# A change to a kernel

A Trainium2 kernel in Tile for eight cores. Each change is traced through the code before it is run; then its result is given, and at the end why.

## The inputs

From the reference program:

~~~python
kernel_name = 'mk_cond_seq_d2_seqx_r4_c0307a'
~~~

The reference program's inputs, by name, type and shape, before any split over the cores:

~~~text
x: bfloat16 [64, 64, 288]
cond_1152: bfloat16 [64, 288]
L0_cond_w_qkv: bfloat16 [288, 864]
L0_cond_b_qkv: bfloat16 [864]
L0_cond_w_proj: bfloat16 [288, 288]
L0_cond_b_proj: bfloat16 [288]
L0_cond_w_fc1: bfloat16 [288, 1152]
L0_cond_b_fc1: bfloat16 [1152]
L0_cond_w_fc2: bfloat16 [1152, 288]
L0_cond_b_fc2: bfloat16 [288]
L0_cond_w_ada: bfloat16 [288, 1728]
L0_cond_b_ada: bfloat16 [1728]
L1_cond_w_adaln: bfloat16 [288, 1728]
L1_cond_b_adaln: bfloat16 [1728]
L1_cond_w_qkv: bfloat16 [288, 864]
L1_cond_b_qkv: bfloat16 [864]
L1_cond_w_proj: bfloat16 [288, 288]
L1_cond_b_proj: bfloat16 [288]
L1_cond_w_gate: bfloat16 [288, 4]
L1_cond_w1: bfloat16 [4, 288, 1152]
L1_cond_b1: bfloat16 [4, 1152]
L1_cond_w2: bfloat16 [4, 1152, 288]
L1_cond_b2: bfloat16 [4, 288]
~~~

## The kernel

This version passes the check below.

~~~python
import concourse.bass as bass
import concourse.tile as tile
from concourse import mybir
from concourse.masks import make_identity
from concourse.kernels.custom_comms.mesh import tile_mesh_allgather_device
BF = mybir.dt.bfloat16
HF = mybir.dt.float16
F32 = mybir.dt.float32
AL = mybir.AluOpType
AF = mybir.ActivationFunctionType
X = mybir.AxisListType.X
PSUM = bass.MemoryType.PSUM
EXP_SET = "natural_log_exp_and_others"
C, NH, HD, HID, NE = 288, 16, 18, 1152, 4
SHARD = ("core_a", "core_b", "hbm")
def input_shard_spec():
    return {"x": (SHARD, None, None), "cond_1152": (SHARD, None)}
def kernel(tc, ins, outs):
    nc = tc.nc
    V, A, G, T, S = nc.vector, nc.scalar, nc.gpsimd, nc.tensor, nc.sync
    out = outs[0]
    pools = []
    def pool(name, bufs=1, **k):
        p = tc.tile_pool(name=name, bufs=bufs, **k)
        pools.append(p)
        return p.__enter__()
    cst = pool("cst")
    wk = pool("wk", 2)
    stg = pool("stg", 1)
    pa = pool("pa", 4, space=PSUM)
    ph = pool("ph", 2, space=PSUM)
    py = pool("py", 2, space=PSUM)
    def att(shape, dt=F32):
        return pa.tile(shape, dt, name="att", tag="att")
    c_sb = cst.tile([8, C], BF, name="c_sb")
    x_in = [cst.tile([128, 2, C], BF, name=f"x_in{h}") for h in range(2)]
    xv = ins["x"].rearrange("(h t b) n c -> h (b n) t c", h=2, t=2)
    S.dma_start(out=c_sb[:], in_=ins["cond_1152"][:, :])
    S.dma_start(out=x_in[0][:], in_=xv[0])
    def wload(key, n, bias=None, src=None, cols=None):
        if n == 6 * C:
            t = stg.tile([97, 3, n], BF, name="ada", tag="big")
        elif n == 2 * C:
            t = stg.tile([97, 3, n], BF, name="qks", tag="qks")
        else:
            t = cst.tile([97, 3, n], BF, name="w_" + key)
        s = ins[key] if src is None else src
        return t, s, (ins[bias][:] if isinstance(bias, str) else bias)
    def wfetch(t, s, b, lo=None, hi=None):
        v = s.rearrange("(k p) n -> p k n", p=96)
        if lo is None:
            S.dma_start(out=t[0:96], in_=v)
            if b is not None:
                S.dma_start(out=t[96:97, 2, :], in_=b.unsqueeze(0))
        else:
            S.dma_start(out=t[0:96, :, lo:hi], in_=v[:, :, lo:hi])
    L = [dict(), dict()]
    nm = [dict(ada="L0_cond_w_ada", bada="L0_cond_b_ada", qkv="L0_cond_w_qkv", bqkv="L0_cond_b_qkv", pr="L0_cond_w_proj", bpr="L0_cond_b_proj"),
          dict(ada="L1_cond_w_adaln", bada="L1_cond_b_adaln", qkv="L1_cond_w_qkv", bqkv="L1_cond_b_qkv", pr="L1_cond_w_proj", bpr="L1_cond_b_proj")]
    for l in range(2):
        n = nm[l]
        ada = wload(n["ada"], 6 * C, n["bada"])
        bq = ins[n["bqkv"]]
        qks = wload(n["qkv"], 2 * C, bq[0:2 * C], src=ins[n["qkv"]][:, 0:2 * C])
        vw = wload(n["qkv"], C, bq[2 * C:3 * C], src=ins[n["qkv"]][:, 2 * C:3 * C])
        pr = wload(n["pr"], C, n["bpr"])
        if l == 0:
            S.dma_start(out=ada[0][96:97, 2, :], in_=ada[2].unsqueeze(0))
            wfetch(*ada, lo=0, hi=2 * C)
            wfetch(*qks)
            wfetch(*vw)
            wfetch(*ada, lo=2 * C, hi=6 * C)
            S.dma_start(out=x_in[1][:], in_=xv[1])
        else:
            wfetch(*ada)
            wfetch(*qks)
            wfetch(*vw)
        wfetch(*pr)
        L[l].update(ada=ada[0], qks=qks[0], vw=vw[0], pr=pr[0])
        if l == 0:
            w1 = wload("L0_cond_w_fc1", HID, "L0_cond_b_fc1")
            wfetch(*w1)
            w2 = cst.tile([128, 9, C], BF, name="w2_0")
            S.dma_start(out=w2[:], in_=ins["L0_cond_w_fc2"].rearrange("(k p) n -> p k n", p=128))
            b2 = cst.tile([1, C], BF, name="b2_0")
            S.dma_start(out=b2[:], in_=ins["L0_cond_b_fc2"][:].unsqueeze(0))
            L[0].update(w1=[w1[0]], w2=[w2], b2=b2)
        else:
            wg = wload("L1_cond_w_gate", NE)
            wfetch(*wg)
            b2 = cst.tile([NE, C], BF, name="b2_1")
            S.dma_start(out=b2[:], in_=ins["L1_cond_b2"][:, :])
            L[1].update(wg=wg[0], b2=b2, w1=[], w2=[])
            for e in range(NE):
                t = cst.tile([97, 3, HID], BF, name=f"w1_{e}")
                wfetch(t, ins["L1_cond_w1"][e], ins["L1_cond_b1"][e])
                w2 = cst.tile([128, 9, C], BF, name=f"w2_1{e}")
                S.dma_start(out=w2[:], in_=ins["L1_cond_w2"][e].rearrange("(k p) n -> p k n", p=128))
                L[1]["w1"].append(t)
                L[1]["w2"].append(w2)
    ident = cst.tile([128, 128], BF, name="ident")
    make_identity(nc, ident[:])
    idh = cst.tile([128, 128], HF, name="idh")
    V.tensor_copy(idh[:], ident[:])
    eps = cst.tile([128, 1], F32, name="eps")
    G.memset(eps[:], 1e-6)
    ones = cst.tile([1, 128], BF, name="ones")
    G.memset(ones[:], 1.0)
    selm = cst.tile([128, 4], F32, name="selm")
    V.tensor_reduce(selm[:], ident[:].rearrange("p (j c) -> p c j", c=32)[:, 0:4, :], axis=X, op=AL.add)
    sel = cst.tile([128, 4, 64], BF, name="sel")
    V.tensor_scalar(sel[:], selm[:].unsqueeze(2).to_broadcast([128, 4, 64]), -1.0, None, op0=AL.mult)
    tri = cst.tile([128, NE, NE], F32, name="tri")
    G.memset(tri[:], 0.0)
    for e in range(1, NE):
        G.memset(tri[:, e, 0:e], 1.0)
    A.preload_act_table_set(EXP_SET)
    es = cst.tile([8, C], F32, name="es")
    A.activation(es[:], c_sb[:], AF.Exp, scale=-1.0)
    V.tensor_scalar(es[:], es[:], 1.0, None, op0=AL.add)
    V.reciprocal(es[:], es[:])
    sc = cst.tile([8, C + 1], HF, name="sc")
    G.memset(sc[:, C:C + 1], 1.0)
    V.tensor_tensor(sc[:, 0:C], es[:], c_sb[:], op=AL.mult)
    sT_p = att([97, 3, 8], HF)
    for k in range(3):
        T.transpose(sT_p[:, k, :], sc[:, 96 * k:96 * k + 97], idh[0:8, 0:8])
    sT = cst.tile([97, 3, 8], HF, name="sT")
    V.tensor_copy(sT[:], sT_p[:])
    sTb = []
    for h in range(2):
        b = cst.tile([97, 3, 256], HF, name=f"sTb{h}")
        V.tensor_copy(b[:].rearrange("p k (b n) -> p k b n", n=64), sT_p[:, :, 4 * h:4 * h + 4].unsqueeze(3).to_broadcast([97, 3, 4, 64]))
        sTb.append(b)
    for l in range(2):
        wp = cst.tile([97, 3, 32, 32], BF, name=f"wqk{l}")
        G.memset(wp[:], 0.0)
        for k in range(3):
            r = 96 + (k == 2)
            G.tensor_copy(wp[0:r, k, :, 0:HD], L[l]["qks"][0:r, k, :].rearrange("p (a b) -> p a b", b=HD))
        L[l]["wqk"] = wp
    KR = [96, 96, 97]
    mods = [[cst.tile([128, 2, 6, C], HF, name=f"mods{l}{h}") for h in range(2)] for l in range(2)]
    def mm3(o, lhs, rhs, start=True):
        for k in range(3):
            T.matmul(o, lhs(k), rhs(k), start=start and k == 0, stop=k == 2)
    def ada_first(h):
        for t in range(2):
            b0 = (2 * h + t) * 2
            for i in range(2):
                p = att([128, C])
                mm3(p[:], lambda k: sTb[h][0:KR[k], k, 128 * t:128 * t + 128],
                    lambda k: L[0]["ada"][0:KR[k], k, C * i:C * i + C])
                if i == 0:
                    A.copy(mods[0][h][:, t, 0, :], p[:])
                else:
                    V.tensor_scalar(mods[0][h][:, t, 1, :], p[:], 1.0, None, op0=AL.add)
    def ada_rest(l):
        lo = 2 if l == 0 else 0
        sb = cst.tile([8, 6, C], HF, name=f"ada{l}")
        for i in range(lo, 6):
            p = att([8, C])
            mm3(p[:], lambda k: sT[0:KR[k], k, :], lambda k: L[l]["ada"][0:KR[k], k, C * i:C * i + C])
            if i in (1, 4):
                V.tensor_scalar(sb[:, i, :], p[:], 1.0, None, op0=AL.add)
            else:
                A.copy(sb[:, i, :], p[:])
        d = nc.dram_tensor(f"ada_d{l}", [8, 6 - lo, C], HF)
        S.dma_start(out=d[:, :, :], in_=sb[:, lo:6, :])
        dv = d[:, :, :].rearrange("(h t b) i c -> h b t i c", h=2, t=2)
        for h in range(2):
            for b in range(2):
                S.dma_start(out=mods[l][h][64 * b:64 * b + 64, :, lo:6, :],
                            in_=dv[h, b].unsqueeze(0).to_broadcast([64, 2, 6 - lo, C]))
    xr = [cst.tile([128, 2, C], F32, name=f"xr{h}") for h in range(2)]
    xm = [[cst.tile([128, 2, C + 1], HF, name=f"xm{h}{i}") for i in range(2)] for h in range(2)]
    ob = [cst.tile([128, 2, C + 1], HF, name=f"ob{h}") for h in range(2)]
    v19 = [cst.tile([128, 2, NH, HD + 1], HF, name=f"v19{h}") for h in range(2)]
    mx = [cst.tile([128, 2, 4, 32], BF, name=f"mx{h}") for h in range(2)]
    for h in range(2):
        for i in range(2):
            G.memset(xm[h][i][:, :, C:C + 1], 1.0)
        G.memset(ob[h][:, :, C:C + 1], 1.0)
        G.memset(v19[h][:, :, :, HD:HD + 1], 1.0)
        G.memset(mx[h][:], 0.0)
    def transpose_half(src, name):
        p = att([97, 3, 256], HF)
        for t in range(2):
            for k in range(3):
                T.transpose(p[:, k, 128 * t:128 * t + 128], src[:, t, 96 * k:96 * k + 97], idh[:])
        d = wk.tile([97, 3, 256], HF, name=name, tag=name)
        V.tensor_copy(d[:], p[:])
        return d
    def layernorm(l, h, x, i):
        st = wk.tile([128, 2, 6], F32, name="st")
        mv = wk.tile([128, 2, 2], F32, name="mv")
        for t in range(2):
            V.bn_stats(st[:, t, :], x[:, t, :])
            V.bn_aggr(mv[:, t, :], st[:, t:t + 1, :])
        rs = wk.tile([128, 2], F32, name="rs")
        A.activation(rs[:], mv[:, :, 1], AF.Ln, bias=eps[:])
        A.activation(rs[:], rs[:], AF.Exp, scale=-0.5)
        m = xm[h][0 if i == 0 else 1]
        for t in range(2):
            V.tensor_scalar(m[:, t, 0:C], x[:, t, :], mv[:, t, 0:1], rs[:, t:t + 1], op0=AL.subtract, op1=AL.mult)
        V.tensor_tensor(m[:, :, 0:C], m[:, :, 0:C], mods[l][h][:, :, i + 1, :], op=AL.mult)
        V.tensor_tensor(m[:, :, 0:C], m[:, :, 0:C], mods[l][h][:, :, i, :], op=AL.add)
        return transpose_half(m, "hT")
    def attention(l, h):
        W = L[l]
        A.preload_act_table_set(EXP_SET)
        x = x_in[h] if l == 0 else xr[h]
        hT = layernorm(l, h, x, 0)
        yield
        qk = wk.tile([128, 8, 256], HF, name="qk")
        for c2 in range(4):
            p = att([128, 2, 256])
            for c in range(2):
                ch = 2 * c2 + c
                for k in range(3):
                    lhs = W["wqk"][0:KR[k], k, 4 * ch:4 * ch + 4, :]
                    T.matmul(p[:, c, :], lhs, hT[0:KR[k], k, :], start=(k == 0), stop=(k == 2))
            A.copy(qk[:, 2 * c2:2 * c2 + 2, :], p[:])
        for t in range(2):
            p = att([128, NH, HD])
            mm3(p[:], lambda k: hT[0:KR[k], k, 128 * t:128 * t + 128], lambda k: W["vw"][0:KR[k], k, :])
            A.copy(v19[h][:, t, :, 0:HD], p[:])
        yield
        m = mx[h]
        for j in range(4):
            p = att([128, 2, 4, 64])
            for t in range(2):
                for c in range(4):
                    for g in range(2):
                        s = slice(128 * t + 64 * g, 128 * t + 64 * g + 64)
                        T.matmul(p[64 * g:64 * g + 64, t, c, :], qk[32 * j:32 * j + HD, c, s],
                                 qk[32 * j:32 * j + HD, 4 + c, s], start=True, stop=True,
                                 tile_position=(32 * j, 64 * g))
            V.tensor_reduce(m[:, :, j, 0:4], p[:], axis=X, op=AL.max)
        p = att([128, 256])
        for t in range(2):
            T.matmul(p[:, 128 * t:128 * t + 128], m[:, t, :, :], ident[:], start=True, stop=True)
        mT = wk.tile([128, 256], BF, name="mT")
        V.tensor_copy(mT[:], p[:])
        yield
        pT = wk.tile([128, 4, 2, 4, 64], HF, name="pT")
        for j in range(4):
            p = att([128, 2, 4, 64])
            for t in range(2):
                for c in range(4):
                    for g in range(2):
                        s = slice(128 * t + 64 * g, 128 * t + 64 * g + 64)
                        o = p[64 * g:64 * g + 64, t, c, :]
                        T.matmul(o, qk[32 * j:32 * j + HD, 4 + c, s], qk[32 * j:32 * j + HD, c, s],
                                 start=True, stop=False, tile_position=(32 * j, 64 * g))
                        T.matmul(o, sel[32 * j:32 * j + 4, c, :], mT[32 * j:32 * j + 4, s],
                                 start=False, stop=True, tile_position=(32 * j, 64 * g))
            A.activation(pT[:, j], p[:], AF.Exp, scale=float(HD) ** -0.5)
        yield
        o = ob[h]
        for t in range(2):
            p = att([128, NH, HD + 1])
            for hh in range(NH):
                c, j = hh // 4, hh % 4
                for g in range(2):
                    r = slice(64 * g, 64 * g + 64)
                    T.matmul(p[r, hh, :], pT[r, j, t, c, :], v19[h][r, t, hh, :], start=True, stop=True,
                             tile_position=(64 * g, 64 * g))
            rd = wk.tile([128, NH], F32, name="rd")
            V.reciprocal(rd[:], p[:, :, HD])
            V.tensor_tensor(o[:, t, 0:C].rearrange("p (a b) -> p a b", b=HD), p[:, :, 0:HD],
                            rd[:].unsqueeze(2).to_broadcast([128, NH, HD]), op=AL.mult)
        oT = transpose_half(o, "oT")
        yield
        for t in range(2):
            p = att([128, C])
            mm3(p[:], lambda k: oT[0:KR[k], k, 128 * t:128 * t + 128], lambda k: W["pr"][0:KR[k], k, :])
            tmp = wk.tile([128, C], F32, name="tmp", tag="tmp")
            V.tensor_tensor(tmp[:], p[:], mods[l][h][:, t, 2, :], op=AL.mult)
            V.tensor_tensor(xr[h][:, t, :], tmp[:], x[:, t, :], op=AL.add)
        h2T = layernorm(l, h, xr[h], 3)
        L[l][f"h2T{h}"] = h2T
        yield
    def ffn(l, h, e, fin, pre=None):
        W = L[l]
        h2T = L[l][f"h2T{h}"]
        hid = wk.tile([128, 9, 256], BF, name="hid")
        for m2 in range(5):
            n = 2 if m2 < 4 else 1
            p = ph.tile([128, 2, 256], F32, name="hp", tag="hp")
            for c in range(n):
                mch = 2 * m2 + c
                mm3(p[:, c, :], lambda k: W["w1"][e][0:KR[k], k, 128 * mch:128 * mch + 128], lambda k: h2T[0:KR[k], k, :])
            A.activation(hid[:, 2 * m2:2 * m2 + n, :], p[:, 0:n, :], AF.Gelu_apprx_tanh)
            yield
        for t in range(2):
            p = py.tile([128, C], F32, name="yp", tag="yp")
            for mch in range(9):
                T.matmul(p[:], hid[:, mch, 128 * t:128 * t + 128], W["w2"][e][:, mch, :], start=(mch == 0),
                         stop=(mch == 8 and pre is None))
            if pre is not None:
                T.matmul(p[:], ones[:], pre[:], start=False, stop=True)
            fin(t, p)
            yield
    def ffn0(h):
        def fin(t, p):
            tmp = wk.tile([128, C], F32, name="tmpf", tag="tmp")
            V.tensor_tensor(tmp[:], p[:], mods[0][h][:, t, 5, :], op=AL.mult)
            G.tensor_tensor(xr[h][:, t, :], tmp[:], xr[h][:, t, :], op=AL.add)
        yield from ffn(0, h, 0, fin, pre=L[0]["b2"])
    osb = cst.tile([128, 4, C], BF, name="osb")
    def moe(h):
        W = L[1]
        h2T = W[f"h2T{h}"]
        lg_p = py.tile([128, 2, NE], F32, name="yp", tag="yp")
        for t in range(2):
            mm3(lg_p[:, t, :], lambda k: h2T[0:96, k, 128 * t:128 * t + 128], lambda k: W["wg"][0:96, k, :])
        lg = wk.tile([128, 2, NE], F32, name="lg")
        V.tensor_copy(lg[:], lg_p[:])
        la = lg[:].unsqueeze(2).to_broadcast([128, 2, NE, NE])
        lb = lg[:].unsqueeze(3).to_broadcast([128, 2, NE, NE])
        gt = wk.tile([128, 2, NE, NE], F32, name="gt")
        eq = wk.tile([128, 2, NE, NE], F32, name="eq")
        V.tensor_tensor(gt[:], la, lb, op=AL.is_gt)
        V.tensor_tensor(eq[:], la, lb, op=AL.is_equal)
        V.tensor_tensor(eq[:], eq[:], tri[:].unsqueeze(1).to_broadcast([128, 2, NE, NE]), op=AL.mult)
        V.tensor_tensor(gt[:], gt[:], eq[:], op=AL.add)
        rk = wk.tile([128, 2, NE], F32, name="rk")
        V.tensor_reduce(rk[:], gt[:], axis=X, op=AL.add)
        ml = wk.tile([128, 2], F32, name="ml")
        V.tensor_reduce(ml[:], lg[:], axis=X, op=AL.max)
        V.tensor_tensor(lg[:], lg[:], ml[:].unsqueeze(2).to_broadcast([128, 2, NE]), op=AL.subtract)
        ex = wk.tile([128, 2, NE], F32, name="ex")
        A.activation(ex[:], lg[:], AF.Exp)
        V.tensor_scalar(rk[:], rk[:], 2.0, None, op0=AL.is_lt)
        V.tensor_tensor(ex[:], ex[:], rk[:], op=AL.mult)
        V.tensor_reduce(ml[:], ex[:], axis=X, op=AL.add)
        V.reciprocal(ml[:], ml[:])
        cw = wk.tile([128, 2, NE], F32, name="cw")
        V.tensor_tensor(cw[:], ex[:], ml[:].unsqueeze(2).to_broadcast([128, 2, NE]), op=AL.mult)
        cwb = wk.tile([128, 2, NE], BF, name="cwb")
        V.tensor_copy(cwb[:], cw[:])
        cT_p = py.tile([NE, 2, 128], BF, name="yp", tag="yp")
        for t in range(2):
            T.transpose(cT_p[:, t, :], cwb[:, t, :], ident[:])
        cT = wk.tile([NE, 2, 128], BF, name="cT")
        V.tensor_copy(cT[:], cT_p[:])
        acc = wk.tile([128, 2, C], F32, name="acc")
        for t in range(2):
            p = py.tile([128, C], F32, name="yp", tag="yp")
            T.matmul(p[:], cT[:, t, :], W["b2"][:], start=True, stop=True)
            V.tensor_copy(acc[:, t, :], p[:])
        yield
        for e in range(NE):
            def fin(t, p, e=e):
                if e < NE - 1:
                    V.scalar_tensor_tensor(acc[:, t, :], p[:], cw[:, t, e:e + 1], acc[:, t, :], op0=AL.mult, op1=AL.add)
                if e == NE - 2:
                    tmp = wk.tile([128, C], F32, name="tmpm", tag="tmp")
                    G.tensor_tensor(tmp[:], acc[:, t, :], mods[1][h][:, t, 5, :], op=AL.mult)
                    G.tensor_tensor(xr[h][:, t, :], tmp[:], xr[h][:, t, :], op=AL.add)
                if e == NE - 1:
                    tmp = wk.tile([128, C], F32, name="tmpl", tag="tmp")
                    V.scalar_tensor_tensor(tmp[:], p[:], cw[:, t, e:e + 1], mods[1][h][:, t, 5, :], op0=AL.mult, op1=AL.mult)
                    V.tensor_tensor(osb[:, 2 * h + t, :], tmp[:], xr[h][:, t, :], op=AL.add)
            yield from ffn(1, h, e, fin)
    def run(*gens):
        live = list(gens)
        while live:
            for g in list(live):
                try:
                    next(g)
                except StopIteration:
                    live.remove(g)
    def seq(*gens):
        for g in gens:
            yield from g
    ada_first(0)
    at00 = attention(0, 0)
    next(at00)
    next(at00)
    ada_rest(0)
    run(at00)
    ada_first(1)
    ada_rest(1)
    run(attention(0, 1))
    run(ffn0(0))
    run(attention(1, 0))
    run(ffn0(1))
    run(attention(1, 1))
    run(moe(0))
    run(moe(1))
    every = stg.tile([128, 8, 4 * C], BF, name="every", tag="big")
    tile_mesh_allgather_device(tc, every[:], osb[:].rearrange("p a b -> p (a b)"), "R P F -> S P R F", replica_groups=[list(range(8))])
    ov = out.rearrange("(r q b) n c -> (b n) r q c", r=8, q=4)
    S.dma_start(out=ov, in_=every[:].rearrange("p r (q c) -> p r q c", q=4))
    for p in reversed(pools):
        p.__exit__(None, None, None)
~~~

## The check

Each version is built for the chip and then run in the instruction-level simulator with its race detector on. The run must end, and the outputs must be finite and agree with the reference within bounds. A version can fail by a data race, a semaphore race, a deadlock, NaN or inf, wrong values, a read of memory that it has not written, or a refusal by the build. The simulator fills memory that was never written with NaN and refuses most reads of bytes that still belong to an earlier tile. Tile gives a tile its slot at its first write; tiles of one tag take their slots in the order in which the code first writes them, while other ready work may be reordered; a deadlock over slots is found when the kernel is built.

## Change 1, to the kernel above

~~~diff
--- before.py
+++ after.py
@@ -5,6 +5,7 @@
 from concourse.kernels.custom_comms.mesh import tile_mesh_allgather_device
 BF = mybir.dt.bfloat16
 HF = mybir.dt.float16
+I32 = mybir.dt.int32
 F32 = mybir.dt.float32
 AL = mybir.AluOpType
 AF = mybir.ActivationFunctionType
@@ -57,47 +58,56 @@
     L = [dict(), dict()]
     nm = [dict(ada="L0_cond_w_ada", bada="L0_cond_b_ada", qkv="L0_cond_w_qkv", bqkv="L0_cond_b_qkv", pr="L0_cond_w_proj", bpr="L0_cond_b_proj"),
           dict(ada="L1_cond_w_adaln", bada="L1_cond_b_adaln", qkv="L1_cond_w_qkv", bqkv="L1_cond_b_qkv", pr="L1_cond_w_proj", bpr="L1_cond_b_proj")]
-    for l in range(2):
+    def load_attn(l):
         n = nm[l]
         ada = wload(n["ada"], 6 * C, n["bada"])
         bq = ins[n["bqkv"]]
         qks = wload(n["qkv"], 2 * C, bq[0:2 * C], src=ins[n["qkv"]][:, 0:2 * C])
         vw = wload(n["qkv"], C, bq[2 * C:3 * C], src=ins[n["qkv"]][:, 2 * C:3 * C])
         pr = wload(n["pr"], C, n["bpr"])
+        S.dma_start(out=ada[0][96:97, 2, :], in_=ada[2].unsqueeze(0))
         if l == 0:
-            S.dma_start(out=ada[0][96:97, 2, :], in_=ada[2].unsqueeze(0))
             wfetch(*ada, lo=0, hi=2 * C)
             wfetch(*qks)
             wfetch(*vw)
+            S.dma_start(out=x_in[1][:], in_=xv[1])
             wfetch(*ada, lo=2 * C, hi=6 * C)
-            S.dma_start(out=x_in[1][:], in_=xv[1])
         else:
-            wfetch(*ada)
+            wfetch(ada[0], ada[1], None)
             wfetch(*qks)
             wfetch(*vw)
         wfetch(*pr)
         L[l].update(ada=ada[0], qks=qks[0], vw=vw[0], pr=pr[0])
-        if l == 0:
-            w1 = wload("L0_cond_w_fc1", HID, "L0_cond_b_fc1")
-            wfetch(*w1)
-            w2 = cst.tile([128, 9, C], BF, name="w2_0")
-            S.dma_start(out=w2[:], in_=ins["L0_cond_w_fc2"].rearrange("(k p) n -> p k n", p=128))
-            b2 = cst.tile([1, C], BF, name="b2_0")
-            S.dma_start(out=b2[:], in_=ins["L0_cond_b_fc2"][:].unsqueeze(0))
-            L[0].update(w1=[w1[0]], w2=[w2], b2=b2)
-        else:
-            wg = wload("L1_cond_w_gate", NE)
-            wfetch(*wg)
-            b2 = cst.tile([NE, C], BF, name="b2_1")
-            S.dma_start(out=b2[:], in_=ins["L1_cond_b2"][:, :])
-            L[1].update(wg=wg[0], b2=b2, w1=[], w2=[])
-            for e in range(NE):
-                t = cst.tile([97, 3, HID], BF, name=f"w1_{e}")
-                wfetch(t, ins["L1_cond_w1"][e], ins["L1_cond_b1"][e])
-                w2 = cst.tile([128, 9, C], BF, name=f"w2_1{e}")
-                S.dma_start(out=w2[:], in_=ins["L1_cond_w2"][e].rearrange("(k p) n -> p k n", p=128))
-                L[1]["w1"].append(t)
-                L[1]["w2"].append(w2)
+        wp = cst.tile([97, 3, 32, 32], BF, name=f"wqk{l}")
+        G.memset(wp[:], 0.0)
+        for k in range(3):
+            r = 96 + (k == 2)
+            G.tensor_copy(wp[0:r, k, :, 0:HD], qks[0][0:r, k, :].rearrange("p (a b) -> p a b", b=HD))
+        L[l]["wqk"] = wp
+    def load_ffn0():
+        w1 = wload("L0_cond_w_fc1", HID, "L0_cond_b_fc1")
+        wfetch(*w1)
+        w2 = cst.tile([128, 9, C], BF, name="w2_0")
+        S.dma_start(out=w2[:], in_=ins["L0_cond_w_fc2"].rearrange("(k p) n -> p k n", p=128))
+        b2 = cst.tile([1, C], BF, name="b2_0")
+        S.dma_start(out=b2[:], in_=ins["L0_cond_b_fc2"][:].unsqueeze(0))
+        L[0].update(w1=[w1[0]], w2=[w2], b2=b2)
+    def load_moe():
+        wg = wload("L1_cond_w_gate", NE)
+        wfetch(*wg)
+        b2 = cst.tile([NE, C], BF, name="b2_1")
+        S.dma_start(out=b2[:], in_=ins["L1_cond_b2"][:, :])
+        L[1].update(wg=wg[0], b2=b2, w1=[], w2=[])
+        for e in range(NE):
+            t = cst.tile([97, 3, HID], BF, name=f"w1_{e}")
+            wfetch(t, ins["L1_cond_w1"][e], ins["L1_cond_b1"][e])
+            w2 = cst.tile([128, 9, C], BF, name=f"w2_1{e}")
+            S.dma_start(out=w2[:], in_=ins["L1_cond_w2"][e].rearrange("(k p) n -> p k n", p=128))
+            L[1]["w1"].append(t)
+            L[1]["w2"].append(w2)
+    man = tc.manual_schedule(engines={mybir.EngineType.Activation, mybir.EngineType.SP})
+    man.__enter__()
+    load_attn(0)
     ident = cst.tile([128, 128], BF, name="ident")
     make_identity(nc, ident[:])
     idh = cst.tile([128, 128], HF, name="idh")
@@ -132,13 +142,6 @@
         b = cst.tile([97, 3, 256], HF, name=f"sTb{h}")
         V.tensor_copy(b[:].rearrange("p k (b n) -> p k b n", n=64), sT_p[:, :, 4 * h:4 * h + 4].unsqueeze(3).to_broadcast([97, 3, 4, 64]))
         sTb.append(b)
-    for l in range(2):
-        wp = cst.tile([97, 3, 32, 32], BF, name=f"wqk{l}")
-        G.memset(wp[:], 0.0)
-        for k in range(3):
-            r = 96 + (k == 2)
-            G.tensor_copy(wp[0:r, k, :, 0:HD], L[l]["qks"][0:r, k, :].rearrange("p (a b) -> p a b", b=HD))
-        L[l]["wqk"] = wp
     KR = [96, 96, 97]
     mods = [[cst.tile([128, 2, 6, C], HF, name=f"mods{l}{h}") for h in range(2)] for l in range(2)]
     def mm3(o, lhs, rhs, start=True):
@@ -164,7 +167,7 @@
             if i in (1, 4):
                 V.tensor_scalar(sb[:, i, :], p[:], 1.0, None, op0=AL.add)
             else:
-                A.copy(sb[:, i, :], p[:])
+                V.tensor_copy(sb[:, i, :], p[:])
         d = nc.dram_tensor(f"ada_d{l}", [8, 6 - lo, C], HF)
         S.dma_start(out=d[:, :, :], in_=sb[:, lo:6, :])
         dv = d[:, :, :].rearrange("(h t b) i c -> h b t i c", h=2, t=2)
@@ -198,8 +201,18 @@
             V.bn_stats(st[:, t, :], x[:, t, :])
             V.bn_aggr(mv[:, t, :], st[:, t:t + 1, :])
         rs = wk.tile([128, 2], F32, name="rs")
-        A.activation(rs[:], mv[:, :, 1], AF.Ln, bias=eps[:])
-        A.activation(rs[:], rs[:], AF.Exp, scale=-0.5)
+        if l == 0 and i == 0:
+            A.activation(rs[:], mv[:, :, 1], AF.Ln, bias=eps[:])
+            A.activation(rs[:], rs[:], AF.Exp, scale=-0.5)
+        else:
+            ve = wk.tile([128, 2], F32, name="ve")
+            ya = wk.tile([128, 2], F32, name="ya")
+            V.tensor_scalar(ve[:], mv[:, :, 1], 1e-6, None, op0=AL.add)
+            V.tensor_scalar(rs[:].bitcast(I32), ve[:].bitcast(I32), -0.5, 1597463007.0, op0=AL.mult, op1=AL.add)
+            for _ in range(2):
+                V.scalar_tensor_tensor(ya[:], rs[:], -0.5, rs[:], op0=AL.mult, op1=AL.mult)
+                V.tensor_tensor(ya[:], ya[:], ve[:], op=AL.mult)
+                V.scalar_tensor_tensor(rs[:], ya[:], 1.5, rs[:], op0=AL.add, op1=AL.mult)
         m = xm[h][0 if i == 0 else 1]
         for t in range(2):
             V.tensor_scalar(m[:, t, 0:C], x[:, t, :], mv[:, t, 0:1], rs[:, t:t + 1], op0=AL.subtract, op1=AL.mult)
@@ -208,7 +221,6 @@
         return transpose_half(m, "hT")
     def attention(l, h):
         W = L[l]
-        A.preload_act_table_set(EXP_SET)
         x = x_in[h] if l == 0 else xr[h]
         hT = layernorm(l, h, x, 0)
         yield
@@ -227,16 +239,17 @@
             A.copy(v19[h][:, t, :, 0:HD], p[:])
         yield
         m = mx[h]
+        ps = [att([128, 2, 4, 64]) for j in range(4)]
+        for t in range(2):
+            for c in range(4):
+                for g in range(2):
+                    s = slice(128 * t + 64 * g, 128 * t + 64 * g + 64)
+                    for j in range(4):
+                        r = slice(32 * j, 32 * j + HD)
+                        T.matmul(ps[j][64 * g:64 * g + 64, t, c, :], qk[r, c, s], qk[r, 4 + c, s], start=True, stop=True,
+                                 tile_position=(32 * j, 64 * g))
         for j in range(4):
-            p = att([128, 2, 4, 64])
-            for t in range(2):
-                for c in range(4):
-                    for g in range(2):
-                        s = slice(128 * t + 64 * g, 128 * t + 64 * g + 64)
-                        T.matmul(p[64 * g:64 * g + 64, t, c, :], qk[32 * j:32 * j + HD, c, s],
-                                 qk[32 * j:32 * j + HD, 4 + c, s], start=True, stop=True,
-                                 tile_position=(32 * j, 64 * g))
-            V.tensor_reduce(m[:, :, j, 0:4], p[:], axis=X, op=AL.max)
+            V.tensor_reduce(m[:, :, j, 0:4], ps[j][:], axis=X, op=AL.max)
         p = att([128, 256])
         for t in range(2):
             T.matmul(p[:, 128 * t:128 * t + 128], m[:, t, :, :], ident[:], start=True, stop=True)
@@ -244,18 +257,24 @@
         V.tensor_copy(mT[:], p[:])
         yield
         pT = wk.tile([128, 4, 2, 4, 64], HF, name="pT")
-        for j in range(4):
-            p = att([128, 2, 4, 64])
-            for t in range(2):
-                for c in range(4):
+        ps = [att([128, 2, 4, 64]) for j in range(4)]
+        for t in range(2):
+            for c in range(4):
+                for i in range(2):
                     for g in range(2):
                         s = slice(128 * t + 64 * g, 128 * t + 64 * g + 64)
-                        o = p[64 * g:64 * g + 64, t, c, :]
-                        T.matmul(o, qk[32 * j:32 * j + HD, 4 + c, s], qk[32 * j:32 * j + HD, c, s],
-                                 start=True, stop=False, tile_position=(32 * j, 64 * g))
-                        T.matmul(o, sel[32 * j:32 * j + 4, c, :], mT[32 * j:32 * j + 4, s],
-                                 start=False, stop=True, tile_position=(32 * j, 64 * g))
-            A.activation(pT[:, j], p[:], AF.Exp, scale=float(HD) ** -0.5)
+                        for j in range(4):
+                            o = ps[j][64 * g:64 * g + 64, t, c, :]
+                            r = slice(32 * j, 32 * j + HD)
+                            if i == 0:
+                                T.matmul(o, qk[r, 4 + c, s], qk[r, c, s], start=True, stop=False, tile_position=(32 * j, 64 * g))
+                            else:
+                                T.matmul(o, sel[32 * j:32 * j + 4, c, :], mT[32 * j:32 * j + 4, s], start=False, stop=True,
+                                         tile_position=(32 * j, 64 * g))
+        yield
+        A.preload_act_table_set(EXP_SET)
+        for j in range(4):
+            A.activation(pT[:, j], ps[j][:], AF.Exp, scale=float(HD) ** -0.5)
         yield
         o = ob[h]
         for t in range(2):
@@ -327,17 +346,16 @@
         V.tensor_tensor(gt[:], gt[:], eq[:], op=AL.add)
         rk = wk.tile([128, 2, NE], F32, name="rk")
         V.tensor_reduce(rk[:], gt[:], axis=X, op=AL.add)
+        V.tensor_scalar(rk[:], rk[:], 2.0, None, op0=AL.is_lt)
+        sl = wk.tile([128, 2, NE], F32, name="sl")
         ml = wk.tile([128, 2], F32, name="ml")
-        V.tensor_reduce(ml[:], lg[:], axis=X, op=AL.max)
-        V.tensor_tensor(lg[:], lg[:], ml[:].unsqueeze(2).to_broadcast([128, 2, NE]), op=AL.subtract)
-        ex = wk.tile([128, 2, NE], F32, name="ex")
-        A.activation(ex[:], lg[:], AF.Exp)
-        V.tensor_scalar(rk[:], rk[:], 2.0, None, op0=AL.is_lt)
-        V.tensor_tensor(ex[:], ex[:], rk[:], op=AL.mult)
-        V.tensor_reduce(ml[:], ex[:], axis=X, op=AL.add)
-        V.reciprocal(ml[:], ml[:])
+        V.tensor_tensor(sl[:], rk[:], lg[:], op=AL.mult)
+        V.tensor_reduce(ml[:], sl[:], axis=X, op=AL.add)
+        V.scalar_tensor_tensor(sl[:], ml[:].unsqueeze(2).to_broadcast([128, 2, NE]), -0.5, lg[:], op0=AL.mult, op1=AL.add)
+        A.activation(sl[:], sl[:], AF.Tanh)
+        V.tensor_scalar(sl[:], sl[:], 0.5, 0.5, op0=AL.mult, op1=AL.add)
         cw = wk.tile([128, 2, NE], F32, name="cw")
-        V.tensor_tensor(cw[:], ex[:], ml[:].unsqueeze(2).to_broadcast([128, 2, NE]), op=AL.mult)
+        V.tensor_tensor(cw[:], sl[:], rk[:], op=AL.mult)
         cwb = wk.tile([128, 2, NE], BF, name="cwb")
         V.tensor_copy(cwb[:], cw[:])
         cT_p = py.tile([NE, 2, 128], BF, name="yp", tag="yp")
@@ -364,32 +382,48 @@
                     V.scalar_tensor_tensor(tmp[:], p[:], cw[:, t, e:e + 1], mods[1][h][:, t, 5, :], op0=AL.mult, op1=AL.mult)
                     V.tensor_tensor(osb[:, 2 * h + t, :], tmp[:], xr[h][:, t, :], op=AL.add)
             yield from ffn(1, h, e, fin)
-    def run(*gens):
-        live = list(gens)
-        while live:
-            for g in list(live):
-                try:
-                    next(g)
-                except StopIteration:
-                    live.remove(g)
-    def seq(*gens):
-        for g in gens:
-            yield from g
+    def go(g, n=1):
+        for _ in range(n):
+            if next(g, "end") == "end":
+                return
     ada_first(0)
-    at00 = attention(0, 0)
-    next(at00)
-    next(at00)
+    ada_first(1)
+    a0, a1 = attention(0, 0), attention(0, 1)
+    go(a0, 2)
     ada_rest(0)
-    run(at00)
-    ada_first(1)
+    load_ffn0()
+    load_attn(1)
+    go(a0, 2)
+    go(a1, 2)
+    go(a0)
+    go(a1, 2)
+    go(a0, 2)
+    go(a1)
     ada_rest(1)
-    run(attention(0, 1))
-    run(ffn0(0))
-    run(attention(1, 0))
-    run(ffn0(1))
-    run(attention(1, 1))
-    run(moe(0))
-    run(moe(1))
+    load_moe()
+    f0, f1 = ffn0(0), ffn0(1)
+    b0, b1 = attention(1, 0), attention(1, 1)
+    go(a1)
+    with tc.high_priority(-2000):
+        go(f0, 99)
+    go(a1, 9)
+    go(b0, 2)
+    with tc.high_priority(-2000):
+        go(f1, 99)
+    go(b0, 2)
+    go(b1, 2)
+    go(b0)
+    go(b1, 2)
+    go(b0, 2)
+    go(b1)
+    m0, m1 = moe(0), moe(1)
+    go(b1)
+    with tc.high_priority(-2000):
+        go(m0, 99)
+    go(b1, 9)
+    with tc.high_priority(-2000):
+        go(m1, 99)
+    man.__exit__(None, None, None)
     every = stg.tile([128, 8, 4 * C], BF, name="every", tag="big")
     tile_mesh_allgather_device(tc, every[:], osb[:].rearrange("p a b -> p (a b)"), "R P F -> S P R F", replica_groups=[list(range(8))])
     ov = out.rearrange("(r q b) n c -> (b n) r q c", r=8, q=4)
~~~

### Trace

1. The diff, hunk by hunk.
- `I32` is added.
- Loads become `load_attn(l)`, `load_ffn0`, `load_moe`. The `wqk{l}` build moves into `load_attn`, the `x_in[1]` load moves earlier, and the ada bias row loads first (stg tags `big` and `qks`, one slot each).
- `tc.manual_schedule(engines={Activation, SP})` covers everything from `load_attn(0)` to the last `go`.
- `ada_rest` evacuates on V instead of A.
- `layernorm` uses an integer-seed inverse square root, except for layer 0, i 0. New wk tiles are `ve` and `ya`.
- The table preload moves to just before the probability exps.
- The score loops open four `att` tiles `ps[0..3]` at once, in both passes. A new `yield` stands between the second pass's matmuls and its exps.
- The gate uses Tanh (`sl`) in place of Exp.
- The driver interleaves generators with `go`; FFN and MoE run under `high_priority(-2000)`.

2. Loads and single-slot stg tags. L1's `ada` shares the `big` slot with L0's. The last readers of L0's tile are `ada_first(0)`, `ada_first(1)` and `ada_rest(0)`, all traced before `load_attn(1)`. L1's `qks` takes the slot after the `wqk0` copies on G, traced inside `load_attn(0)`. Row 96 of k=2 is written by the bias DMA, and `wfetch(ada[0], ada[1], None)` fills rows 0 to 95. The row-96 reads at k=2 are therefore covered. Names are also defined in time: `W["w1"]` of layer 0 is set by `load_ffn0()` before `ffn0`, and `W["wg"]` by `load_moe()` before `moe`.

3. Is the new rsqrt right? `ve` is var + 1e-6. The seed is 1597463007 - 0.5*bits, computed in fp32. At about 1e9 the rounding is tens to a hundred counts, negligible against a 2^23 mantissa. One trip gives ya = -0.5*y*y*ve, then y = (ya + 1.5)*y, which is Newton's step. Two trips bring roughly 3% error down to about 5e-6. The values hold.

4. Gate. `rk` is 1 on the two selected experts. `ml` sums the two selected logits a and b. For a, `sl` is a - (a+b)/2 = (a-b)/2, and 0.5*tanh((a-b)/2) + 0.5 is the sigmoid of a-b. That equals the two-way softmax, and multiplying by `rk` masks the rest.

5. PSUM groups in the new score loops. The four j are different row tiles, and each writes its own `ps[j]` bank, so no two row tiles share a bank. In one bank, for given t, c, the order is i=0 g=0, i=0 g=1, i=1 g=0, i=1 g=1. The g=1 start clears quadrants 2 and 3 only: the Trainium skill's PSUM page says that a first matmul clears the bits of the bank only on the quadrants it writes. The g=0 partial in quadrants 0 and 1 keeps its bits until its second matmul. The next c starts after both have closed, and finished data is not cleared.

6. Slots of `att`. `pa` has `bufs=4`, unchanged, and a `[128, 2, 4, 64]` fp32 tile is 512*4 = 2048 bytes, one bank. PSUM is 4 + 2 + 2 = 8 banks, full. `ps` therefore takes every `att` slot. In the first pass the four `V.tensor_reduce` lines release them, and the following `p = att([128, 256])` takes the freed first slot. V is not under manual order and depends on nothing later, so this closes.

7. Second pass: `ps` now lives across a `yield`. The yields of `attention`, numbered:
- Y1 after hT
- Y2 after v19
- Y3 after mT
- Y4 after the score matmuls (new)
- Y5 after the exps
- Y6 after oT
- Y7 after h2T

8. The driver by hand. `go(a0, 2)` reaches Y2. `ada_rest(0)` uses and frees `att` tiles by V. The next `go(a0, 2)` reaches Y3, then Y4. At Y4 all four slots hold a0's scores. Their only readers are the four `A.activation(pT[:, j], ps[j][:], AF.Exp, ...)` lines, not yet traced.

9. Next is `go(a1, 2)`. Its ACT instructions in code order are Ln and Exp for `rs`, then `A.copy(qk[:, 2 * c2:2 * c2 + 2, :], p[:])` four times, then `A.copy(v19[h]...)` twice. Only after these does `go(a0)` trace a0's preload and exps. Its `att` tiles are one in `transpose_half` (hT), four for qk and two for v. All are first written after a0's `ps[0..3]`.

10. Can a1's hT tile get a slot? One of a0's `ps` must be released, which takes a0's exp. If ACT could be reordered, that exp would be ready as soon as the matmuls end and the slots would drain. ACT, however, is in the `engines` set of `manual_schedule`. Its implementation is not printed; its name and the hand interleaving indicate that ACT keeps the traced order. Under that order a0's exp stands behind a1's `A.copy(qk...)`.

11. The cycle: a1's `A.copy(qk)` needs the qk matmuls. These need hT from `V.tensor_copy(d[:], p[:])`, which needs the transposes. The transposes need an `att` slot, which needs a0's exp, which stands behind a1's `A.copy(qk)` on ACT. No fifth slot exists, and no other reader frees one.

12. Is it confined to this place? For `go(a1, 2)` to Y4 followed by `go(a0, 2)`, a0's Y5 to Y7 has no ACT work, because `layernorm(..., 3)` now uses V. a1's exps are then next on ACT and the slots drain. For `go(b0, 2)` to Y4 followed by `go(b1, 2)`, the qk copies of b1 again precede b0's exps, so the same cycle recurs.

13. Low-priority FFN. It uses `ph` and `py`, not `att`. f0's gelus need h2T of a0, already computed from earlier ACT work, so no added loop shows there. The shared `tmp` tag has two slots, with readers on V and G only.

14. Weighing. Values, bits and load order hold. The slot cycle of step 11 does not depend on timing: four held slots, a fixed ACT order, and a needed slot upstream of an earlier ACT instruction. The build's scheduler should be unable to place a1's first transpose and should report a deadlock. The remaining doubt is whether `manual_schedule` really fixes ACT to code order.

Verdict before the run: it deadlocks (chance of passing: 10 in 100).

### Result

The version deadlocked.

~~~text
concourse.bass_interp.DeadlockException: Deadlock detected!
Tile att_581 (needed by I-582, InstMatmult from kernel.py::193) is waiting for a slot of tag 'att' (without tag= or offset=, a tile's tag is its name) of pool 'pa' (bufs=4); all of that tag's slots are held by att_436, att_437, att_438, att_439.
Tile every_2704 (needed by I-2707, InstRemoteDMABroadcastHostgenTriggerAnt from custom_comms/mesh.py::135) is waiting for a slot of tag 'big' of pool 'stg' (bufs=1); all of that tag's slots are held by ada_341.
If the tiles on a line above must be live at the same time, raise bufs= for their tag or give some of them another tag.
Core 0, ins I-583, InstMatmult from kernel.py::193 deadlocked waiting for instruction I-582, InstMatmult from kernel.py::193 to start in instruction I-583
Core 0, ins I-584, InstMatmult from kernel.py::193 deadlocked waiting for instruction I-582, InstMatmult from kernel.py::193 to start in instruction I-584
Core 0, ins I-586, InstMatmult from kernel.py::193 deadlocked waiting for instruction I-585, InstMatmult from kernels/tile_own_a
~~~

## Trying a fix

Steps 7 to 11 found this fault. att_436 to att_439 are a0's ps[0..3], held at Y4. att_581, wanted by transpose I-582, is a1's hT tile. The second line, every_2704 waiting for ada_341, likely only follows. Step 12's repeat in b0 and b1 needs the same cure.

~~~diff
--- before.py
+++ after.py
@@ -258,4 +258,5 @@
         yield
         pT = wk.tile([128, 4, 2, 4, 64], HF, name="pT")
+        yield
         ps = [att([128, 2, 4, 64]) for j in range(4)]
         for t in range(2):
@@ -272,5 +273,4 @@
                                 T.matmul(o, sel[32 * j:32 * j + 4, c, :], mT[32 * j:32 * j + 4, s], start=False, stop=True,
                                          tile_position=(32 * j, 64 * g))
-        yield
         A.preload_act_table_set(EXP_SET)
         for j in range(4):
~~~

The yield moves above the second pass's tiles, so no generator stops with slots waiting for untraced exps. Seven yields remain, so every count in the driver and the traced order on ACT stay as they were. Four slots suffice: a1's copies drain before a0's scores open. No space is added. The risk is a second fault hidden by the early stop, in the later stages, the integer seed or the order of the low-priority FFN; the hand count shows none. Chance of passing: 86 in 100.

The patched version passed the check.

The run confirms that one `yield` moved above the second `ps` list clears the cycle for `a0` with `a1` and, through the same function, for `b0` with `b1`; the patched version was not run on a chip. It cures the fault, with all stops and the traced ACT order kept. It gives up tracing the waiting generator's second score pass ahead of the other's front half. No other printed place needs mending.

## Why change 1 failed

The rule that decides the case is that, when every slot of a tag is held across a `yield`, at least one must be freed by an instruction that does not stand, on an engine kept in traced order, behind work needing a new slot of that tag. It comes from the code and the message together; that ACT keeps traced order is read from `tc.manual_schedule` and the result. Before the change the matmuls of each second-pass `att` score tile were followed at once by its exp, with no `yield` between.

On a chip. The build stops while the instructions are being ordered, so no program exists and nothing reaches a chip.

The trace in hindsight. The forecast was right. Steps 6 to 11 decided it, and they hold. Recounted: 2 × 4 × 64 fp32 is 2048 bytes, one bank; the seven yields are as numbered, Y4 being the new one. Step 10 rested on a guess, that `manual_schedule` holds the scalar engine to traced order; the result supports it, although the message does not state it. Step 12's second cycle, `b0` with `b1`, was not reached in the failing run. Steps 3 and 4 on values are borne out by the patched version, which keeps those lines and passes.

To carry over. When generators are interleaved by hand and one engine keeps traced order, count the PSUM slots held across each `yield`. Where they are all the slots of the tag, check that whatever frees at least one of them does not stand, on that engine, behind work that needs a new slot of the same tag.
